# A change to a kernel

A Trainium2 kernel in raw Bass. Each change is traced through the code before it is run; then its result is given, and at the end why.

## The inputs

From the reference program:

~~~python
kernel_name = 'mk_gnn_preln_d2_gnn_r8_15b216'
~~~

The reference program's inputs, by name, type and shape:

~~~text
x: float32 [12500, 128]
src: int32 [400000]
dst: int32 [400000]
edge_attr_64: float32 [400000, 64]
edge_type_8: int32 [400000]
edge_weight1: float32 [400000, 1]
L0_gnn_We1: float32 [320, 32]
L0_gnn_be1: float32 [32]
L0_gnn_We2: float32 [32, 128]
L0_gnn_be2: float32 [128]
L0_gnn_Wn1: float32 [256, 64]
L0_gnn_bn1: float32 [64]
L0_gnn_Wn2: float32 [64, 128]
L0_gnn_bn2: float32 [128]
L1_gnn_W: float32 [8, 128, 128]
L1_gnn_b: float32 [8, 128]
~~~

## The kernel

This version passes the check below. Parts that the changes do not touch are left out, as marked.

~~~python
import concourse.bass as bass
from concourse import mybir
from contextlib import ExitStack
def gnn_two_layers(nc, x, src_t, dst_t, etype_t, weight_t, dst_c, edge_cols,
                   we1, be1, we2, be2, wn1, bn1, wn2, bn2, w_rel, b_rel, out):
    f32, bf16, i32, u32 = mybir.dt.float32, mybir.dt.bfloat16, mybir.dt.int32, mybir.dt.uint32
    ALU, ACT, AX = mybir.AluOpType, mybir.ActivationFunctionType, mybir.AxisListType
    ds = bass.ds
    P = 128
    NPAD, D = x.shape
    TPG = 7
    NG = NPAD // (P * TPG)
    NTILE = NG * TPG
    TC = 4
    CH = TC * P
    NCH = src_t.shape[1] // TC
    NROW = dst_c.shape[0]
    NPAIR = NCH // 2
    SL = 4
    W = 32
    EA = edge_cols.shape[1] // 2
    H1 = we2.shape[0]
    H2 = wn2.shape[0]
    QR = H1 + H2
    R = w_rel.shape[0]
    MAXPASS = (NPAD + W - 1) // W
# ... lines 27 to 32 stand in the diff
    p_tab = nc.dram_tensor("p_tab", [NPAD, H1], f32).ap()
    qr_tab = nc.dram_tensor("qr_tab", [3, NPAD, QR], bf16).ap()
    h_tab = nc.dram_tensor("h_tab", [NPAD, D], f32).ap()
    base_d = nc.dram_tensor("base_d", [QP, QC], f32).ap()
    range_d = nc.dram_tensor("range_d", [QP, QC], f32).ap()
    ctx = ExitStack()
    with ctx:
        def sb(name, shape, dt=f32):
            return ctx.enter_context(nc.sbuf_tensor(name, shape, dt))
        def sem(name):
            return ctx.enter_context(nc.semaphore(name))
        def slot_sems(name, n=SL):
            return [sem(f"{name}{k}") for k in range(n)]
        w_node = sb("w_node", [P, P])
        bias_node = sb("bias_node", [P, P])
        w1_pair = sb("w1_pair", [P, 2, P])
        w2_tile = sb("w2_tile", [P, TC, P])
        wn1_msg = sb("wn1_msg", [P, H2])
        wn2_half = sb("wn2_half", [P, 2, P])
# ... lines 52 to 55 left out
        ident = sb("ident", [P, P])
        fold_tiles = sb("fold_tiles", [P, W])
        iota_i = sb("iota_i", [P, W], i32)
        iota_f = sb("iota_f", [P, W])
        iota_key_i = sb("iota_key_i", [P, R, W], i32)
        iota_key = sb("iota_key", [P, R, W])
        row_i = sb("row_i", [3 * W, 1], i32)
# ... lines 63 to 75 left out
        res = sb("res", [P, NTILE, D])
# ... lines 77 to 85 left out
        pass_i = in_agg(MAXPASS, 1).bitcast(i32)
        pass_f = in_agg(MAXPASS, 1)
        x_in = sb("x_in", [P, 2, TPG, D])
        hT = sb("hT", [P, TPG * P])
        stats = sb("stats", [P, 2, TPG, 6])
        mv = sb("mv", [P, 2, TPG, 2])
# ... lines 92 to 104 left out
        def table_rows(first, n, dt=f32):
# ... lines 106 to 108 left out
        pqr = table_rows(0, P)
        qr_res = table_rows(P, QR)
        qr_hi, qr_mid, qr_lo = (table_rows(P + QR + k * QR // 2, QR, bf16) for k in range(3))
        ea = [in_shared("edges", TC * EA) for s in range(SL)]
        prow = [in_shared("edges", TC * H1).rearrange("p (t o) -> p t o", o=H1) for s in range(SL)]
        msg1_sb, msg2_sb = (in_shared("edges", CH) for _ in range(2))
        rows_place = sb("rows_place", [P, SL * TC * D])
        dst_wide = [rows_place[0:3 * W, s * CH:(s + 1) * CH].bitcast(i32) for s in range(SL)]
        rows = [rows_place[:, s * TC * D:(s + 1) * TC * D].rearrange("p (t d) -> p t d", d=D) for s in range(SL)]
        RW = R * W
        hot_rel = [shared[:, k * TC * RW:(k + 1) * TC * RW].rearrange("p (t n) -> p t n", n=RW) for k in range(2)]
        rel_sums = [x_in[:, k, :, :].rearrange("p j d -> p (j d)")[:, 0:2 * RW].rearrange("p (r c n) -> p r c n", r=R, c=2)
                    for k in range(2)]
        et_w = [sb(f"et_w{s}", [P, TC, R]) for s in range(SL)]
        w_sums = [sb(f"w_sums{k}", [R, 2, W]) for k in range(2)]
        offset = [sb(f"offset{k}", [P, 2 * TC]) for k in range(2)]
        key = [sb(f"key{k}", [P, 2 * TC]) for k in range(2)]
        idx = [sb(f"idx{s}", [P, TC], i32) for s in range(SL)]
        qr_w = [sb(f"qr_w{s}", [3 * W, QR], bf16) for s in range(SL)]
        hot = [sb(f"hot{s}", [P, TC, W]) for s in range(SL)]
        hotT = [sb(f"hotT{s}", [3 * W, CH], bf16) for s in range(2)]
# ... lines 130 to 135 stand in the diff
        node_consts_landed = sem("node_consts_landed")
        dst_landed = sem("dst_landed")
        dstf_landed = sem("dstf_landed")
        zeroed = sem("zeroed")
        ident_set = sem("ident_set")
        ramps_set = sem("ramps_set")
        fold_step = sem("fold_step")
        range_set = sem("range_set")
        range_stored = sem("range_stored")
        range_back = sem("range_back")
        prep_step, edges_set = sem("prep_step"), sem("edges_set")
        ids_landed, weight_landed = sem("ids_landed"), sem("weight_landed")
        passes_set = sem("passes_set")
        x_in_moved = slot_sems("x_in_moved", 2)
        stats_done, aggr_done, eps_added = sem("stats_done"), sem("aggr_done"), sem("eps_added")
        std_done, rstd_done, centred = sem("std_done"), sem("rstd_done"), sem("centred")
        h_done, res_done = sem("h_done"), slot_sems("res_done", 2)
        h_transposed, hT_copied = slot_sems("h_transposed", 2), sem("hT_copied")
        pqr_ready, pqr_biased = sem("pqr_ready"), sem("pqr_biased")
        hi_done, res1_done, mid_done = sem("hi_done"), sem("res1_done"), sem("mid_done")
        lo_done = sem("lo_done")
        p_stored, parts_stored = slot_sems("p_stored", 2), slot_sems("parts_stored", 2)
        agg_staged, agg_transposed = slot_sems("agg_staged", 2), slot_sems("agg_transposed", 2)
        mid_added, mid_centred = slot_sems("mid_added", 2), slot_sems("mid_centred", 2)
        mid_h_done = slot_sems("mid_h_done", 2)
        agg_cleared = sem("agg_cleared")
        out_stored = sem("out_stored")
        fin_even, fin_relu, fin_odd = sem("fin_even"), sem("fin_relu"), sem("fin_odd")
        pass_ready = sem("pass_ready")
        pass_step = sem("pass_step")
        idx_landed, ea_landed = slot_sems("idx_landed"), slot_sems("ea_landed")
        qr_landed, prow_landed = slot_sems("qr_landed"), slot_sems("prow_landed")
        dst_wide_landed = slot_sems("dst_wide_landed")
        h1_summed, h2_summed, hot_built = slot_sems("h1_summed"), slot_sems("h2_summed"), slot_sems("hot_built")
        msg1_summed, msg2_summed = sem("msg1_summed"), sem("msg2_summed")
        tiles_summed, chunk_summed = sem("tiles_summed"), sem("chunk_summed")
        h1_done, msg1_done, h2_done = sem("h1_done"), sem("msg1_done"), sem("h2_done")
        msg2_biased, msg2_done = sem("msg2_biased"), sem("msg2_done")
        tiles_copied, agg_added = sem("tiles_copied"), sem("agg_added")
        idx1_landed, rows_landed = slot_sems("idx1_landed"), slot_sems("rows_landed")
        offsets_set, keys_set, hot1_built = sem("offsets_set"), sem("keys_set"), slot_sems("hot1_built")
# ... lines 177 to 182 stand in the diff
            (w_node[:, H1:2 * H1], we1[D:2 * D, :]),
            (w_node[:, 2 * H1:P], wn1[0:D, :]),
        ]
        bias_node_parts = [
            (bias_node[:, H1:2 * H1], be1.partition_broadcast(P)),
            (bias_node[:, 2 * H1:P], bn1.partition_broadcast(P)),
        ]
        N_NODE_CONST = len(w_node_parts) + len(bias_node_parts)
        edge_consts = [
            (wn1_msg[:, :], wn1[D:2 * D, :]),
            (be2_col[:, :], be2.rearrange("(p o) -> p o", o=1)),
            (w_rel_sb[:, :, :], w_rel.rearrange("r f o -> f r o")),
            (b_rel_sb[:, :], b_rel),
        ] + [(bn2_rep[:, t * D:(t + 1) * D], bn2.partition_broadcast(P)) for t in range(TC)] + [
            (w1_pair[b * EA:(b + 1) * EA, q, (2 * q + b) * H1:(2 * q + b + 1) * H1], we1[2 * D:2 * D + EA, :])
            for q in range(2) for b in range(2)
        ] + [(w2_tile[j * H1:(j + 1) * H1, j, :], we2) for j in range(TC)] \
          + [(wn2_half[a * H2:(a + 1) * H2, a, :], wn2) for a in range(2)]
        N_CONST = len(edge_consts)
        MOVES = 16 * (NG // 2)
        HALVES = ((0, 4), (4, TPG))
        SLOT_USES = [(NCH - s + SL - 1) // SL for s in range(SL)]
        HALF_USES = [(NPAIR + 1) // 2, NPAIR // 2]
        class Chunk:
            def __init__(self, m, quad, u):
                self.m, self.slot, q = m, u % SL, quad + u // SL
                self.i = q * SL + self.slot
                self.turn = m * SLOT_USES[self.slot] + q
                self.n = m * NCH + self.i
        class Pair:
            def __init__(self, m, quad, u):
                quad, self.half = quad + u // 2, u % 2
                self.chunks = [Chunk(m, quad, 2 * self.half + k) for k in range(2)]
                self.turn = m * HALF_USES[self.half] + quad
                self.other_turn = m * HALF_USES[1 - self.half] + quad + self.half
                self.n = m * NPAIR + 2 * quad + self.half
                self.m, self.quad = m, quad
                self.tiles = ds((quad * SL + 2 * self.half) * TC, 2 * TC)
        def paired(m_, eng, step):
            L = (NPAIR - 2) // 2
            at = lambda i, quad=0: Pair(m_, quad + i // 2, i % 2)
            step(at(0), None, at(1))
            with eng.Fori(0, L) as quad:
                for i in range(1, 3):
                    step(at(i, quad), at(i - 1, quad), at(i + 1, quad))
# ... lines 228 to 233 stand in the diff
                self.i = it * 2 + b
                self.n = self.i + phase * NG
                self.turn = it + phase * (NG // 2)
        def lagged(eng, step, phase=0):
            L = (NG - 4) // 2
            at = lambda i, it=0: Group(it + i // 2, i % 2, phase)
            for i in range(3):
                step(at(i), at(i - 1) if i else None, at(i + 1))
            with eng.Fori(0, L) as it:
                for i in range(3, 5):
                    step(at(i, it), at(i - 1, it), at(i + 1, it))
            for i in range(2 * L + 3, NG):
                step(at(i), at(i - 1), at(i + 1) if i + 1 < NG else None)
            step(None, at(NG - 1), None)
        def all_groups(eng, step, phase=0):
            for b in range(2):
                step(Group(0, b, phase))
            with eng.Fori(1, NG // 2) as it:
                for b in range(2):
                    step(Group(it, b, phase))
        def wait_if(eng, semaphore, count):
            if not (isinstance(count, int) and count == 0):
                eng.wait_ge(semaphore, count)
        def all_chunks(eng, m, step):
            with eng.Fori(0, NCH // SL) as quad:
                for u in range(SL):
                    step(Chunk(m, quad, u))
            for u in range(NCH % SL):
                step(Chunk(m, NCH // SL, u))
        def pipelined(m_, eng, step):
            L = (NCH - 3) // SL
            at = lambda i, quad=0: Chunk(m_, quad + i // SL, i % SL)
# ... lines 266 to 273 left out
            step(None, None, at(NCH - 1), None)
        def all_free(eng, *semaphores):
            for semaphore in semaphores:
                eng.nop(nofuse=True).then_inc(semaphore, 1)
        def hold(eng):
            eng.nop(nofuse=True)
        def number_of_passes(eng):
            eng.wait_ge(passes_set, 1)
            return eng.value_load(passes_i[0:1, 0:1], min_val=1, max_val=MAXPASS)
        def window_start(eng, c):
            return eng.value_load(base_i[0:1, ds(c.i, 1)], min_val=0, max_val=TOP)
        def node_rows(t, group):
            return t[ds(group * (TPG * P), TPG * P), :].rearrange("(j p) d -> p j d", p=P)
        def wide(ap, n):
            p, a = ap.shape
            return ap.rearrange("p (a b) -> p a b", b=1).broadcast_to([p, a, n])
# ... lines 290 to 359 stand in the diff
                sp.dma_start(x_in[:, k.b, :, :], node_rows(x, k.i)).then_inc(x_in_moved[k.b], 16)
            load_x(Group(0, 0))
            load_x(Group(0, 1))
            for there, source in w_node_parts:
                sp.dma_start(there, source).then_inc(node_consts_landed, 16)
            sp.wait_ge(zeroed, 1)
            for there, source in bias_node_parts:
                sp.dma_start(there, source).then_inc(node_consts_landed, 16)
            sp.dma_start(dst_rows[:, :, :], dst_c.rearrange("(q k) e -> q k e", q=QP)).then_inc(dst_landed, 16)
            def store_tables(k):
                b = k.b
                sp.wait_ge(pqr_biased, 2 * k.n + 2)
                hold(sp)
                sp.dma_start(node_rows(p_tab, k.i), pqr[b][:, :, 0:H1]).then_inc(p_stored[b], 16)
                sp.wait_ge(lo_done, k.n + 1)
                hold(sp)
                for t, part in enumerate((qr_hi, qr_mid, qr_lo)):
                    sp.dma_start(node_rows(qr_tab[t], k.i), part[b][:, :, :]).then_inc(parts_stored[b], 16)
            def step(k, before):
                sp.wait_ge(res_done[k.b], k.turn + 1)
                hold(sp)
                load_x(Group(k.it + 1, k.b))
                if before:
                    store_tables(before)
            last = NG // 2 - 1
            step(Group(0, 0), None)
            sp.dma_start(dst_f[:, :].bitcast(i32), dst_t).then_inc(dstf_landed, 16)
            step(Group(0, 1), Group(0, 0))
            sp.wait_ge(zeroed, 4)
            for there, source in edge_consts[:N_CONST // 2]:
                sp.dma_start(there, source).then_inc(consts_landed, 16)
            step(Group(1, 0), Group(0, 1))
            for there, source in edge_consts[N_CONST // 2:]:
                sp.dma_start(there, source).then_inc(consts_landed, 16)
# ... lines 394 to 402 left out
            with sp.Fori(1, last - 1) as it:
                piece = ds(it * cols - cols, cols)
                step(Group(it, 1), Group(it, 0))
                sp.dma_start(et_key[:, piece].bitcast(i32), etype_t[:, piece]).then_inc(ids_landed, 16)
# ... lines 407 to 411 left out
            sp.wait_ge(parts_stored[0], 48 * (NG // 2))
            passes = number_of_passes(sp)
            def layer0_pass(m):
                sp.wait_ge(pass_ready, m + 1)
                hold(sp)
                def step(c):
                    s = c.slot
                    sp.wait_ge(h1_summed[s], c.turn + 1)
                    hold(sp)
                    sp.dma_start(idx[s][:, :], src_t[:, ds(c.i * TC, TC)]).then_inc(idx_landed[s], 16)
                    sp.dma_start(ea[s][:, :], edge_cols[ds(c.i, 1), :, :].rearrange("c p n -> (c p) n")).then_inc(ea_landed[s], 16)
                    sp.wait_ge(hot_built[s], c.turn + 1)
                    hold(sp)
                    sp.dma_start(dst_wide[s], dst_c[ds(c.i, 1), :].rearrange("c e -> (c e)").partition_broadcast(3 * W))\
                      .then_inc(dst_wide_landed[s], 16)
                    sp.wait_ge(parts_stored[1], 48 * (NG // 2))
                    start = window_start(sp, c)
                    sp.wait_ge(h2_summed[s], c.turn + 1)
                    hold(sp)
                    sp.dma_start(qr_w[s][:, :], qr_tab[:, ds(start, W), :]).then_inc(qr_landed[s], 16)
                all_chunks(sp, m, step)
            with sp.Fori(0, passes) as m:
                layer0_pass(m)
            with sp.Fori(0, NG // 2) as it:
                for b in range(2):
                    sp.wait_ge(mid_h_done[b], it + 1)
                    hold(sp)
                    sp.dma_start(node_rows(h_tab, it * 2 + b), x_in[:, b, :, :]).then_inc(x_in_moved[b], 16)
            for b in range(2):
# ... lines 441 to 452 stand in the diff
                for b in range(2):
                    g = it * 2 + b
                    if b == 0:
                        sp.wait_ge(fin_even, 2 * it + 2)
                    else:
                        sp.wait_ge(fin_odd, it + 2)
# ... lines 459 to 464 stand in the diff
            def std_of(k):
                act.wait_ge(eps_added, k.n + 1)
                act.activation(std[:, k.b, :], var_eps[:, k.b, :], ACT.Sqrt).then_inc(std_done, 1)
            def step(group, before, after):
                if group:
                    b = group.b
                    act.wait_ge(h_transposed[b], 2 * group.turn + 1)
                    act.activation(hT[:, 0:4 * P], bank[0][:, 0:4 * P], ACT.Copy).then_inc(hT_copied, 1)
                    act.wait_ge(h_transposed[b], 2 * group.turn + 2)
                    act.activation(hT[:, 4 * P:TPG * P], bank[1][:, 0:(TPG - 4) * P], ACT.Copy).then_inc(hT_copied, 1)
                if before:
                    b = before.b
                    act.wait_ge(pqr_biased, 2 * before.n + 2)
                    act.activation(qr_hi[b], pqr[b][:, :, H1:P], ACT.Copy).then_inc(hi_done, 1)
                if after:
                    std_of(after)
                if before:
                    act.wait_ge(res1_done, before.n + 1)
                    act.activation(qr_mid[b], qr_res[b], ACT.Copy).then_inc(mid_done, 1)
# ... lines 484 to 486 left out
            act.activation(dst_f[:, :], dst_f[:, :].bitcast(i32), ACT.Copy).then_inc(edges_set, 1)
            def relu_h2(c):
                act.wait_ge(h2_summed[c.slot], c.turn + 2)
                act.activation(h2_sb[:, :], ps_h2[:, 0:2 * P], ACT.Relu).then_inc(h2_done, 1)
            def copy_tile_sums(c):
                act.wait_ge(tiles_summed, c.n + 1)
                act.activation(tile_sums[:, :], ps_tiles[:, 0:D], ACT.Copy).then_inc(tiles_copied, 1)
# ... lines 494 to 500 left out
            passes = number_of_passes(act)
            def step(c, before, before2, after):
                if before:
                    relu_h2(before)
                if before2:
                    copy_tile_sums(before2)
                if c:
                    relu_msg1(c)
                if before:
                    relu_msg2(before)
            with act.Fori(0, passes) as m:
                pipelined(m, act, step)
            def stage_agg(it, g, b):
                wait_if(act, agg_transposed[b], 2 * it)
                act.activation(agg_group[b][:, :], agg[:, ds(g * (TPG * P), TPG * P)], ACT.Copy).then_inc(agg_staged[b], 1)
            act.wait_ge(agg_added, passes * NCH + 1)
            stage_agg(0, 0, 0)
            def step(group, before, after):
                if after:
                    stage_agg(after.it, after.i, after.b)
                if group:
                    std_of(group)
                if before:
                    b = before.b
                    act.wait_ge(rstd_done, before.n + 1)
                    act.wait_ge(mid_centred[b], before.it + 1)
                    for j in range(TPG):
                        ins = act.activation(x_in[:, b, j, :], x_in[:, b, j, :], ACT.Relu, scale=rstd[:, b, j:j + 1])
                    ins.then_inc(mid_h_done[b], 1)
            lagged(act, step, phase=1)
            act.wait_ge(ids_landed, 16 * (NG // 2 - 3))
            act.activation(et_key[:, :], et_key[:, :].bitcast(i32), ACT.Copy, scale=float(KEY), bias=1.0).then_inc(edges_set, 1)
            def copy_sums(p):
                for k, c in enumerate(p.chunks):
                    if k == 0:
                        act.wait_ge(projected[p.half], p.turn + 1)
                    act.wait_ge(scattered[c.slot], c.turn + 2)
                    act.activation(rel_sums[p.half][:, :, k, :],
                                   bank[c.slot][:, 0:RW].rearrange("p (r n) -> p r n", n=W), ACT.Copy)
                    act.activation(w_sums[p.half][:, k, :], bank[c.slot][0:R, RW:RW + W], ACT.Copy)\
                       .then_inc(sums_copied[c.slot], 1)
# ... lines 542 to 547 left out
            for b in range(2):
                act.wait_ge(pair_added[b], passes * HALF_USES[b] + 1)
            def relu_odd(it):
                act.wait_ge(fin_odd, it + 1)
                for a, (t0, t1) in enumerate(HALVES):
                    act.wait_ge(agg_transposed[1], 2 * (it + NG // 2) + a + 1)
                    act.activation(x_in[:, 1, t0:t1, :], bank[2 + a][:, 0:(t1 - t0) * P].rearrange("p (j d) -> p j d", d=D),
                                   ACT.Relu).then_inc(fin_relu, 1)
# ... lines 556 to 563 left out
        def _(dve):
            all_free(dve, *hot_built, *pair_added)
            def statistics(k, there):
# ... lines 567 to 574 left out
                ins.then_inc(aggr_done, 1)
                dve.wait_ge(aggr_done, k.n + 1)
                dve.tensor_scalar_add(var_eps[:, b, :], mv[:, b, :, 1], EPS).then_inc(eps_added, 1)
# ... lines 578 to 580 left out
            def first_norm(k):
                b = k.b
                dve.wait_ge(x_in_moved[b], 16 * k.turn + 16)
                hold(dve)
                statistics(k, lambda j: x_in[:, b, j, :])
                wait_if(dve, h_transposed[b], 2 * k.turn)
                wait_if(dve, res_done[b], k.turn)
                dve.tensor_tensor(h[b], x_in[:, b, :, :], wide(mv[:, b, :, 0], D), ALU.subtract).then_inc(centred, 1)
# ... lines 589 to 618 left out
            def step(group, before, after):
                if group:
                    first_norm(group)
                if before:
                    add_bias(before)
                if group and isinstance(group.i, int) and group.i == 0:
                    ramps()
                    dve.wait_ge(node_consts_landed, 16 * N_NODE_CONST)
                if group and isinstance(group.i, int) and group.i == 1:
                    least_and_range()
# ... lines 629 to 658 left out
            passes = number_of_passes(dve)
# ... lines 660 to 677 left out
            def step(c, before, before2, after):
                if c:
                    relu_h1(c)
                if after:
                    build_hot(after)
                if before2:
                    add_chunk(before2)
                if before:
                    bias_msg2(before)
# ... lines 687 to 692 left out
            def step(group, before, after):
                if group:
                    b = group.b
                    for a, (t0, t1) in enumerate(HALVES):
                        there = res[:, ds(group.i * TPG + t0, t1 - t0), :]
                        dve.wait_ge(agg_transposed[b], 2 * group.it + a + 1)
                        dve.tensor_tensor(there, there, bank[2 * b + a][:, 0:(t1 - t0) * P].rearrange("p (j d) -> p j d", d=D),
                                          ALU.add).then_inc(mid_added[b], 1)
                    dve.wait_ge(mid_added[b], 2 * group.it + 2)
                    hold(dve)
                    wait_if(dve, mid_centred[b], group.it)
                    hold(dve)
                    statistics(group, lambda j: res[:, ds(group.i * TPG + j, 1), :].rearrange("p j d -> p (j d)"))
                if before:
                    wait_if(dve, mid_h_done[before.b], before.it)
                    hold(dve)
                    reciprocals(before)
# ... lines 710 to 718 left out
            def build_hot1(p):
# ... lines 720 to 723 left out
                for n, c in enumerate(p.chunks):
                    dve.wait_ge(scattered[c.slot], c.turn + 1)
                    match_window(c)
                    for t in range(TC):
                        at = ds(c.i * TC + t, 1)
# ... lines 729 to 734 left out
                for n, c in enumerate(p.chunks):
                    u = c.slot
                    if p.half:
                        dve.wait_ge(scattered[u - 2], p.m * SLOT_USES[u - 2] + p.quad + 2)
                    else:
                        dve.wait_ge(scattered[u + 2], p.m * SLOT_USES[u + 2] + p.quad + 1)
                        dve.wait_ge(scattered[u], c.turn + 1)
# ... lines 742 to 746 left out
            def add_pair(p):
                for n, c in enumerate(p.chunks):
                    start = window_start(dve, c)
                    dve.wait_ge(projected[p.half], p.turn + 2)
                    if n == 0:
                        dve.wait_ge(pair_added[p.half], p.turn + 1)
                        dve.wait_ge(pair_added[1 - p.half], p.other_turn + 1)
                    else:
                        dve.wait_ge(half_added, p.n + 1)
                    dve.tensor_tensor(agg[:, ds(start, W)], agg[:, ds(start, W)], bank[4 + p.half][:, n * W:(n + 1) * W],
                                      ALU.add).then_inc(pair_added[p.half] if n else half_added, 1)
            def step1(pair, before, after):
                if after:
                    build_hot1(after)
                if before:
                    add_pair(before)
# ... lines 763 to 768 left out
            with dve.Fori(0, NG // 2) as it:
                for a, (t0, t1) in enumerate(HALVES):
                    dve.wait_ge(agg_transposed[0], 2 * (it + NG // 2) + a + 1)
                    there = res[:, ds(it * 2 * TPG + t0, t1 - t0), :]
# ... lines 773 to 777 left out
        def _(pe):
            all_free(pe, *h1_summed, *h2_summed, *scattered, *projected)
            pe.wait_ge(ident_set, 2)
# ... lines 781 to 790 left out
            def step(k):
                pe.wait_ge(h_done, k.n + 1)
                wait_if(pe, hT_copied, 2 * k.n)
                for a, (t0, t1) in enumerate(HALVES):
                    for j in range(t0, t1):
                        ins = pe.transpose(bank[a][:, (j - t0) * P:(j - t0 + 1) * P], h[k.b][:, j, :], ident[:, :])
                    ins.then_inc(h_transposed[k.b], 1)
                wait_if(pe, pqr_biased, 2 * k.n)
                for a, (t0, t1) in enumerate(HALVES):
                    pe.wait_ge(hT_copied, 2 * k.n + a + 1)
                    for j in range(t0, t1):
                        ins = pe.matmul(bank[2 + a][:, (j - t0) * P:(j - t0 + 1) * P],
                                        hT[:, j * P:(j + 1) * P], w_node[:, :], start=True, stop=True)
                    ins.then_inc(pqr_ready, 1)
# ... lines 805 to 807 left out
            def sum_h1(c):
                s = c.slot
                pe.wait_ge(ea_landed[s], 16 * c.turn + 16)
                for q in range(2):
                    pe.matmul(ps_h1[:, 0:P], w1_pair[:, q, :], ea[s][:, q * P:(q + 1) * P], start=(q == 0), stop=False)
                pe.wait_ge(qr_landed[s], 16 * c.turn + 16)
                pe.wait_ge(hot_built[s], c.turn + 2)
# ... lines 815 to 817 left out
                pe.wait_ge(prow_landed[s], 16 * TC * c.turn + 16 * TC)
                pe.matmul(ps_h1[:, 0:P], prow[s][:, :, :].rearrange("p t o -> p (t o)"), ident[:, :], start=False, stop=True)\
                  .then_inc(h1_summed[s], 1)
# ... lines 821 to 825 left out
            def sum_h2(c):
                s = c.slot
                pe.wait_ge(msg1_done, c.n + 1)
                for a in range(2):
                    there = ps_h2[a * H2:(a + 1) * H2, 0:2 * P]
# ... lines 831 to 847 left out
            def sum_chunk(c):
                pe.wait_ge(tiles_copied, c.n + 1)
                pe.wait_ge(agg_added, c.n + 1)
                pe.matmul(ps_agg[:, 0:W], tile_sums[:, :], fold_tiles[:, :], start=True, stop=True).then_inc(chunk_summed, 1)
            passes = number_of_passes(pe)
            def step(c, before, before2, after):
                if before:
                    sum_h2(before)
                if c:
                    sum_h1(c)
                if before2:
                    sum_tiles(before2)
                if c:
                    sum_msg1(c)
                if before2:
                    sum_chunk(before2)
                if before:
                    sum_msg2(before)
# ... lines 866 to 878 stand in the diff
                ins.then_inc(scattered[s], 1)
            def project(p):
                for c in p.chunks:
                    pe.wait_ge(sums_copied[c.slot], c.turn + 2)
                pe.wait_ge(pair_added[p.half], p.turn + 1)
                there = bank[4 + p.half][:, 0:2 * W]
                for r in range(R):
                    pe.matmul(there, w_rel_sb[:, r, :], rel_sums[p.half][:, r, :, :].rearrange("p c n -> p (c n)"),
# ... lines 887 to 900 stand in the diff
           L0_gnn_Wn1, L0_gnn_bn1, L0_gnn_Wn2, L0_gnn_bn2, L1_gnn_W, L1_gnn_b):
    import numpy as np
    import concourse.bacc as bacc
    from concourse import mybir
    from concourse.bass_utils import run_bass_kernel_spmd
    nodes, width = x.shape
    edges = src.shape[0]
    group, chunk, tiles, block = 2 * 7 * 128, 512, 4, 2 * 512
    n_pad = -(-nodes // group) * group - nodes
    e_pad = -(-edges // block) * block - edges
    n_chunks = (edges + e_pad) // chunk
    def padded(a, n, value=0):
        a = np.asarray(a)
        return np.concatenate([a, np.full((n,) + a.shape[1:], value, a.dtype)])
    def by_partition(a):
        return np.ascontiguousarray(a.reshape(n_chunks, chunk // tiles, tiles).transpose(1, 0, 2).reshape(chunk // tiles, -1))
# ... lines 917 to 941 left out
~~~

## The check

Each version is built for the chip and then run in the instruction-level simulator with its race detector on. The run must end, and the outputs must be finite and agree with the reference within bounds. A version can fail by a data race, a semaphore race, a deadlock, NaN or inf, wrong values, a read of memory that it has not written, or a refusal by the build. The simulator fills memory that was never written with NaN and refuses most reads of bytes that still belong to an earlier tile. The race detector takes semaphore waits and drains, with what follows from them, as order. Queue order serves between TensorE's matmuls and transposes, except in the row-tile case below; on another engine it does not order a compute instruction's write after an earlier compute instruction's read, whatever the distance. It also counts as data races, when nothing orders them, two engines on one PSUM bank and 32-partition quadrant, reads included; two matmuls from different row tiles of one tiling mode into one bank and quadrant; and two Pool instructions in which different Q7 cores both read or both write the same 16 partitions, the cores being counted from each operand's start partition. A wait on an engine's compute instruction covers its earlier compute instructions. Most reads of SBUF or PSUM bytes last written under another tensor's name are refused, padding included.

## Change 1, to the kernel above

~~~diff
--- before.py
+++ after.py
@@ -27,6 +27,9 @@
     TOP = NPAD - W
     KEY = W + 2
     EPS = 1e-5
+    SUP = 16
+    NSUP = NCH // SUP
+    SINGLE_AT = 13
     assert NG % 2 == 0 and NCH % 2 == 0 and NCH > 2 * SL and TC * H1 == P and 2 * H2 == P and 2 * EA == P and 3 * W <= P
     QP = max(q for q in range(1, P + 1) if NROW % q == 0)
     QC = NROW // QP
@@ -130,6 +133,8 @@
         h1_sb = sb("h1_sb", [P, P])
         h2_sb = sb("h2_sb", [P, 2 * P])
         tile_sums = sb("tile_sums", [P, D])
+        single_rows = h[0][:, 0:2, :]
+        row_ids = h[0][0:1, 2:4, :].bitcast(i32)
         bank = [ctx.enter_context(nc.psum_tensor(f"bank{k}", [P, 512], f32)) for k in range(8)]
         ps_h1, ps_msg1, ps_h2, ps_msg2, ps_tiles, ps_agg = bank[0:6]
         consts_landed = sem("consts_landed")
@@ -177,6 +182,7 @@
         scattered, sums_copied = slot_sems("scattered"), slot_sems("sums_copied")
         projected, half_added, pair_added = slot_sems("projected", 2), sem("half_added"), slot_sems("pair_added", 2)
         pass1_ready, pass1_step = sem("pass1_ready"), sem("pass1_step")
+        row_ids_landed, single_landed = sem("row_ids_landed"), sem("single_landed")
         block = ctx.enter_context(nc.Block())
         w_node_parts = [
             (w_node[:, 0:H1], we1[0:D, :]),
@@ -228,6 +234,27 @@
             for i in range(2 * L + 1, NPAIR):
                 step(at(i), at(i - 1), at(i + 1) if i + 1 < NPAIR else None)
             step(None, at(NPAIR - 1), None)
+        SINGLE_ROWS = [12 if u % 2 == 0 and u < 12 else 8 for u in range(SINGLE_AT)]
+        assert sum(SINGLE_ROWS) == P and NSUP % 2 == 0 and NSUP * SUP + SINGLE_AT < NCH
+        class Single:
+            def __init__(self, m, k, half):
+                self.n, self.half = m * NSUP + k, half
+                self.ids_turn = m * (NSUP + 1) + k
+                self.k = k
+        def superchunks(eng, m, step):
+            with eng.Fori(0, NSUP // 2) as two:
+                for half in range(2):
+                    for u in range(SUP):
+                        step(Chunk(m, two * (2 * SUP // SL) + (half * SUP + u) // SL, u % SL), u, Single(m, two * 2 + half, half))
+            for u in range(NSUP * SUP, NCH):
+                step(Chunk(m, 0, u), None, None)
+        def tiles_gathered(c, u, single):
+            if c.slot != SINGLE_AT % SL:
+                return TC * c.turn + TC
+            before = c.m * (TC * SLOT_USES[c.slot] - NSUP)
+            if single is None:
+                return before + TC * (c.i // SL + 1) - NSUP
+            return before + single.k * (TC * SUP // SL - 1) + (TC * (u // SL + 1) - (u >= SINGLE_AT))
         class Group:
             def __init__(self, it, b, phase=0):
                 self.it, self.b = it, b
@@ -290,70 +317,6 @@
         def tiled(ap, n):
             p, a = ap.shape
             return ap.rearrange("p (b a) -> p b a", b=1).broadcast_to([p, n, a])
-        @block.gpsimd
-        def _(pool):
-            all_free(pool, fin_odd)
-            pool.memset(bias_node[:, 0:H1], 0.0).then_inc(zeroed, 1)
-            pool.memset(w1_pair[:, :, :], 0.0).then_inc(zeroed, 1)
-            pool.memset(w2_tile[:, :, :], 0.0).then_inc(zeroed, 1)
-            pool.memset(wn2_half[:, :, :], 0.0).then_inc(zeroed, 1)
-            pool.iota(iota_i[:, :], [[1, W]], base=0, channel_multiplier=0).then_inc(ramps_set, 1)
-            pool.iota(iota_key_i[:, :, :], [[KEY, R], [1, W]], base=1, channel_multiplier=0).then_inc(ramps_set, 1)
-            for k in range(3):
-                pool.wait_ge(ramps_set, k + 2)
-                pool.iota(row_i[k * W:(k + 1) * W, :], [[0, 1]], base=0, channel_multiplier=1).then_inc(ramps_set, 1)
-            pool.wait_ge(ramps_set, 5)
-            pool.memset(ident[:, :], 0.0).then_inc(ident_set, 1)
-            pool.wait_ge(ident_set, 1)
-            pool.affine_select(out=ident[:, :], in_=ident[:, :], compare_op=ALU.not_equal, fill=1.0, base=0,
-                               pattern=[[-1, P]], channel_multiplier=1).then_inc(ident_set, 1)
-            pool.iota(pass_i[:, :], [[W, MAXPASS]], base=0, channel_multiplier=0).then_inc(ramps_set, 1)
-            def gather(c, table, rows_of, used, idx_there, landed):
-                s = c.slot
-                pool.wait_ge(used[s], c.turn + 1)
-                hold(pool)
-                pool.wait_ge(idx_there[s], 16 * c.turn + 16)
-                hold(pool)
-                for t in range(TC):
-                    pool.indirect_dma_start(
-                        out=rows_of[s][:, t, :], out_offset=None, in_=table,
-                        in_offset=bass.IndirectOffsetOnAxis(ap=idx[s][:, t:t + 1], axis=0),
-                    ).then_inc(landed[s], 16)
-            def step(group, before, after):
-                if group:
-                    b = group.b
-                    pool.wait_ge(x_in_moved[b], 16 * group.turn + 16)
-                    pool.wait_ge(h_done, group.n + 1)
-                    pool.tensor_tensor(res[:, ds(group.i * TPG, TPG), :], h[b], x_in[:, b, :, :], ALU.add).then_inc(res_done[b], 1)
-                if before:
-                    b = before.b
-                    pool.wait_ge(hi_done, before.n + 1)
-                    pool.tensor_tensor(qr_res[b], pqr[b][:, :, H1:P], qr_hi[b], ALU.subtract).then_inc(res1_done, 1)
-                    pool.wait_ge(mid_done, before.n + 1)
-                    pool.tensor_tensor(qr_lo[b], qr_res[b], qr_mid[b], ALU.subtract).then_inc(lo_done, 1)
-            lagged(pool, step)
-            for b in range(2):
-                pool.wait_ge(p_stored[b], 16 * (NG // 2))
-            pool.wait_ge(parts_stored[0], 48 * (NG // 2))
-            passes = number_of_passes(pool)
-            with pool.Fori(0, passes) as m:
-                all_chunks(pool, m, lambda c: gather(c, p_tab, prow, h1_summed, idx_landed, prow_landed))
-            def centre(k):
-                pool.wait_ge(aggr_done, k.n + 1)
-                hold(pool)
-                pool.wait_ge(x_in_moved[k.b], MOVES + 16 * k.it)
-                pool.tensor_tensor(x_in[:, k.b, :, :], res[:, ds(k.i * TPG, TPG), :], wide(mv[:, k.b, :, 0], D), ALU.subtract)\
-                    .then_inc(mid_centred[k.b], 1)
-            all_groups(pool, centre, phase=1)
-            for b in range(2):
-                pool.wait_ge(x_in_moved[b], 2 * MOVES)
-            passes = number_of_passes(pool)
-            with pool.Fori(0, passes) as m:
-                all_chunks(pool, m, lambda c: gather(c, h_tab, rows, scattered, idx1_landed, rows_landed))
-            with pool.Fori(0, NG // 2) as it:
-                pool.wait_ge(fin_relu, 2 * it + 2)
-                there = res[:, ds((it * 2 + 1) * TPG, TPG), :]
-                pool.tensor_tensor(there, there, x_in[:, 1, :, :], ALU.add).then_inc(fin_odd, 1)
         @block.sync
         def _(sp):
             def load_x(k):
@@ -441,12 +404,29 @@
                 sp.wait_ge(x_in_moved[b], 2 * MOVES)
             passes = number_of_passes(sp)
             def layer1_pass(m):
-                def step(c):
+                def load_ids(k, half):
+                    sp.dma_start(row_ids[0:1, half, :], src_t[:, ds((k * SUP + SINGLE_AT) * TC, 1)].rearrange("p o -> o p"),
+                                 allow_slow_non_contiguous=True)\
+                      .then_inc(row_ids_landed, 16)
+                def step(c, u, single):
                     s = c.slot
                     sp.wait_ge(scattered[s], c.turn + 1)
                     hold(sp)
                     sp.dma_start(idx[s][:, :], src_t[:, ds(c.i * TC, TC)]).then_inc(idx1_landed[s], 16)
-                all_chunks(sp, m, step)
+                    if single is None:
+                        return
+                    if u == 0:
+                        sp.wait_ge(row_ids_landed, 16 * single.ids_turn + 16)
+                        hold(sp)
+                        load_ids(single.k + 1, 1 - single.half)
+                    if u < SINGLE_AT:
+                        first, n = sum(SINGLE_ROWS[:u]), SINGLE_ROWS[u]
+                        _, at = nc.values_load_multi_w_load_instructions(
+                            row_ids[0:1, single.half, first:first + n], engines=(sp.engine,), min_val=0, max_val=NPAD - 1)
+                        for p, row in zip(range(first, first + n), at):
+                            sp.dma_start(single_rows[p:p + 1, single.half, :], h_tab[ds(row, 1), :]).then_inc(single_landed, 16)
+                load_ids(0, 0)
+                superchunks(sp, m, step)
             with sp.Fori(0, passes) as m:
                 layer1_pass(m)
             with sp.Fori(0, NG // 2) as it:
@@ -459,6 +439,72 @@
                     hold(sp)
                     sp.dma_start(node_rows(out, g), res[:, ds(g * TPG, TPG), :]).then_inc(out_stored, 16)
             sp.wait_ge(out_stored, 16 * NG)
+        @block.gpsimd
+        def _(pool):
+            all_free(pool, fin_odd)
+            pool.memset(bias_node[:, 0:H1], 0.0).then_inc(zeroed, 1)
+            pool.memset(w1_pair[:, :, :], 0.0).then_inc(zeroed, 1)
+            pool.memset(w2_tile[:, :, :], 0.0).then_inc(zeroed, 1)
+            pool.memset(wn2_half[:, :, :], 0.0).then_inc(zeroed, 1)
+            pool.iota(iota_i[:, :], [[1, W]], base=0, channel_multiplier=0).then_inc(ramps_set, 1)
+            pool.iota(iota_key_i[:, :, :], [[KEY, R], [1, W]], base=1, channel_multiplier=0).then_inc(ramps_set, 1)
+            for k in range(3):
+                pool.wait_ge(ramps_set, k + 2)
+                pool.iota(row_i[k * W:(k + 1) * W, :], [[0, 1]], base=0, channel_multiplier=1).then_inc(ramps_set, 1)
+            pool.wait_ge(ramps_set, 5)
+            pool.memset(ident[:, :], 0.0).then_inc(ident_set, 1)
+            pool.wait_ge(ident_set, 1)
+            pool.affine_select(out=ident[:, :], in_=ident[:, :], compare_op=ALU.not_equal, fill=1.0, base=0,
+                               pattern=[[-1, P]], channel_multiplier=1).then_inc(ident_set, 1)
+            pool.iota(pass_i[:, :], [[W, MAXPASS]], base=0, channel_multiplier=0).then_inc(ramps_set, 1)
+            def gather(c, table, rows_of, used, idx_there, landed, tiles=range(TC)):
+                s = c.slot
+                pool.wait_ge(used[s], c.turn + 1)
+                hold(pool)
+                pool.wait_ge(idx_there[s], 16 * c.turn + 16)
+                hold(pool)
+                for t in tiles:
+                    pool.indirect_dma_start(
+                        out=rows_of[s][:, t, :], out_offset=None, in_=table,
+                        in_offset=bass.IndirectOffsetOnAxis(ap=idx[s][:, t:t + 1], axis=0),
+                    ).then_inc(landed[s], 16)
+            def step(group, before, after):
+                if group:
+                    b = group.b
+                    pool.wait_ge(x_in_moved[b], 16 * group.turn + 16)
+                    pool.wait_ge(h_done, group.n + 1)
+                    pool.tensor_tensor(res[:, ds(group.i * TPG, TPG), :], h[b], x_in[:, b, :, :], ALU.add).then_inc(res_done[b], 1)
+                if before:
+                    b = before.b
+                    pool.wait_ge(hi_done, before.n + 1)
+                    pool.tensor_tensor(qr_res[b], pqr[b][:, :, H1:P], qr_hi[b], ALU.subtract).then_inc(res1_done, 1)
+                    pool.wait_ge(mid_done, before.n + 1)
+                    pool.tensor_tensor(qr_lo[b], qr_res[b], qr_mid[b], ALU.subtract).then_inc(lo_done, 1)
+            lagged(pool, step)
+            for b in range(2):
+                pool.wait_ge(p_stored[b], 16 * (NG // 2))
+            pool.wait_ge(parts_stored[0], 48 * (NG // 2))
+            passes = number_of_passes(pool)
+            with pool.Fori(0, passes) as m:
+                all_chunks(pool, m, lambda c: gather(c, p_tab, prow, h1_summed, idx_landed, prow_landed))
+            def centre(k):
+                pool.wait_ge(aggr_done, k.n + 1)
+                hold(pool)
+                pool.wait_ge(x_in_moved[k.b], MOVES + 16 * k.it)
+                pool.tensor_tensor(x_in[:, k.b, :, :], res[:, ds(k.i * TPG, TPG), :], wide(mv[:, k.b, :, 0], D), ALU.subtract)\
+                    .then_inc(mid_centred[k.b], 1)
+            all_groups(pool, centre, phase=1)
+            for b in range(2):
+                pool.wait_ge(x_in_moved[b], 2 * MOVES)
+            passes = number_of_passes(pool)
+            def step1(c, u, single):
+                gather(c, h_tab, rows, scattered, idx1_landed, rows_landed, range(1 if single and u == SINGLE_AT else 0, TC))
+            with pool.Fori(0, passes) as m:
+                superchunks(pool, m, step1)
+            with pool.Fori(0, NG // 2) as it:
+                pool.wait_ge(fin_relu, 2 * it + 2)
+                there = res[:, ds((it * 2 + 1) * TPG, TPG), :]
+                pool.tensor_tensor(there, there, x_in[:, 1, :, :], ALU.add).then_inc(fin_odd, 1)
         @block.scalar
         def _(act):
             all_free(act, *sums_copied)
@@ -866,13 +912,17 @@
             with pe.Fori(0, passes) as m:
                 pipelined(m, pe, step)
             all_groups(pe, lambda k: transpose_agg(k, k.it, mid_added))
-            def scatter(c):
+            def scatter(c, u, single):
                 s = c.slot
                 pe.wait_ge(hot1_built[s], c.turn + 1)
-                pe.wait_ge(rows_landed[s], 16 * TC * c.turn + 16 * TC)
+                alone = single and u == SINGLE_AT
+                pe.wait_ge(rows_landed[s], 16 * tiles_gathered(c, u, single))
+                if alone:
+                    pe.wait_ge(single_landed, 16 * P * single.n + 16 * P)
                 pe.wait_ge(sums_copied[s], c.turn + 1)
                 for t in range(TC):
-                    pe.matmul(bank[s][:, 0:RW], rows[s][:, t, :], hot_rel[s % 2][:, t, :], start=(t == 0), stop=(t == TC - 1))
+                    there = single_rows[:, single.half, :] if alone and t == 0 else rows[s][:, t, :]
+                    pe.matmul(bank[s][:, 0:RW], there, hot_rel[s % 2][:, t, :], start=(t == 0), stop=(t == TC - 1))
                 for t in range(TC):
                     ins = pe.matmul(bank[s][0:R, RW:RW + W], et_w[s][:, t, :], hot[s][:, t, :],
                                     start=(t == 0), stop=(t == TC - 1))
@@ -887,14 +937,23 @@
                               start=(r == 0), stop=False)
                 pe.matmul(there, b_rel_sb[:, :], w_sums[p.half][:, :, :].rearrange("p c n -> p (c n)"), start=False, stop=True)\
                   .then_inc(projected[p.half], 1)
-            def step1(pair, before, after):
+            def step1(pair, before, u, single):
                 if pair:
-                    for c in pair.chunks:
-                        scatter(c)
+                    for k, c in enumerate(pair.chunks):
+                        scatter(c, u + k if single else None, single)
                 if before:
                     project(before)
+            PAIRS = SUP // 2
             with pe.Fori(0, passes) as m:
-                paired(m, pe, step1)
+                at = lambda i, two=0: Pair(m, two * PAIRS + i // 2, i % 2)
+                step1(at(0), None, 0, Single(m, 0, 0))
+                with pe.Fori(0, NSUP // 2) as two:
+                    for i in range(1, 2 * PAIRS + 1):
+                        ahead, half, u = i // (2 * PAIRS), i // PAIRS % 2, i % PAIRS * 2
+                        step1(at(i, two), at(i - 1, two), u, Single(m, (two + ahead) * 2 + half, half))
+                for i in range(NSUP * PAIRS + 1, NPAIR):
+                    step1(at(i), at(i - 1), None, None)
+                step1(None, at(NPAIR - 1), None, None)
             all_groups(pe, lambda k: transpose_agg(k, k.it + NG // 2, (fin_even, fin_relu)))
     return nc
 def kernel(x, src, dst, edge_attr_64, edge_type_8, edge_weight1, L0_gnn_We1, L0_gnn_be1, L0_gnn_We2, L0_gnn_be2,
~~~

### Trace

1. Hunks in order.
 - Constants: SUP=16, NSUP=NCH//16, SINGLE_AT=13.
 - `single_rows = h[0][:, 0:2, :]` and `row_ids = h[0][0:1, 2:4, :]`, as i32, become new names over `h[0]`.
 - Two single semaphores are added, `row_ids_landed` and `single_landed`.
 - Helpers: SINGLE_ROWS, `Single`, `superchunks`, `tiles_gathered`.
 - The gpsimd block moves after sync. Its `gather` gains a tile range, and its layer-1 loop uses `superchunks`.
 - SP loads ids, reads them into registers, and copies 128 rows of `h_tab` one by one.
 - PE `scatter` takes tile 0 of chunk u=13 from `single_rows`, and the PE pair loop is unrolled by two superchunks.

2. Chunk indices. `Chunk(m, two * 8 + (half * 16 + u) // 4, u % 4)` gives q = 8·two + 4·half + u//4.
 - two=0, half=0, u=13: q=3, slot 1, i=13.
 - two=1, half=1, u=15: q=8+7=15, slot 3, i=63, which is the last chunk of superchunk 3.
 - Tail `Chunk(m, 0, u)` has q=u//4 and i=u.
 The loops visit every chunk once, in order, on SP and Pool alike.

3. PE loop. PAIRS=8.
 - i=1 gives half 0, u=2, chunks 2 and 3.
 - i=8 gives half 1, u=0, quad 4, chunks 16 and 17.
 - i=14 gives u=12, so chunk 13 of that superchunk is k=1 of the pair.
 - i=16 gives ahead=1, half 0, u=0, the first pair of the next two superchunks.
 On the last trip i=16 reaches the first tail pair with single.k=NSUP. The tail then starts at NSUP·8+1. No pair is lost or doubled, and each `before` is the preceding pair.

4. Do the `rows_landed` counts match the Pool's increments? Slot 1 gets 3 gathers at u=13 and 4 otherwise.
 - k=0: u=1 waits for 4, u=5 for 8, u=9 for 12, u=13 for 16−1=15.
 - k=1, u=1: 15+4=19, and the gathers up to there are 4+4+4+3+4=19.
 - Tail pair carrying Single k=NSUP, u=1: 15·NSUP+4. The tail formula 4(4·NSUP+1)−NSUP gives the same.
 - Per pass: 4·SLOT_USES[1]−NSUP.
 The `return before + single.k * (TC * SUP // SL - 1)` line closes the count.

5. Row split: u = 0, 2, 4, 6, 8, 10 carry 12 each, which is 72. The seven others carry 8 each, which is 56. The total is 128, so all partitions of `single_rows[:, half, :]` are written before the PE reads them, provided that the wait means what it says. Row p holds `src_t[p, (16k+13)·4]`, the same index that tile 0 of the chunk would use at partition p. The values are right.

6. Could a row be written while the PE still reads the same half? Half h of superchunk k was last read at chunk 16(k−2)+13 = 16k−19. At u=0 of superchunk k, SP passes `sp.wait_ge(scattered[s], c.turn + 1)`, which means that chunk 16k−4 has finished. A wait on the PE covers its earlier instructions, and 16k−19 is earlier. That reuse is ordered.

7. Ids. `load_ids(0, 0)` increments to 16 and u=0 of k=0 waits for 16. It then issues `load_ids(1, 1)`, and k=1 waits for 32. One id load at a time is in flight within a pass, so that wait is unambiguous. The last prefetch has column (NSUP·16+13)·4, which the assert keeps inside `src_t`. With more than one pass, that prefetch goes to half 0 and the next pass's `load_ids(0, 0)` writes half 0 with no wait on `row_ids_landed` between. The question of a write-write race between the two arises only if `passes` exceeds 1, which depends on the data.
 Overwriting ids of half 0 at k=1, u=0 follows SP's own register reads at k=0, u=12. Those reads supply the row addresses of copies that SP has already issued. No semaphore is in that chain, so it is a lesser doubt.

8. Does `h[0]` lie free in layer 1? Its definition and that of `agg_group` are among the lines left out, so overlap cannot be judged. `single_rows` and `row_ids` are written and read under the same name, and SP starts them after `sp.wait_ge(x_in_moved[b], 2 * MOVES)`, past the middle phase.

9. Can increments other than the intended ones meet the new PE wait? Every row copy does `.then_inc(single_landed, 16)`, on one semaphore for both halves. The PE waits at chunk 16k+13 with `pe.wait_ge(single_landed, 16 * P * single.n + 16 * P)`, which is 2048 for n=0. Take k=0.
 - SP issues the last eight rows at u=12. It then passes u=13, 14 and 15, whose waits need only chunks 9, 10 and 11 scattered, and it issues no rows there.
 - At k=1, u=0, which is chunk 16, slot 0, turn 4, `sp.wait_ge(scattered[0], 5)` needs uses 0 to 3 of slot 0 done, plus the initial one. The last of these is chunk 12.
 - The PE scatters chunk 12 and increments `scattered[0]` before it comes to chunk 13's wait, because the pair runs `for k, c in enumerate(pair.chunks)` in order.
 - So SP can go on through `row_ids_landed` (32, long since landed) and issue twelve rows of superchunk 1, adding up to 192 to `single_landed`, while the PE is still at the wait for 2048.

10. Does anything else hold those twelve back until superchunk 0's rows have landed? SP never waits on `single_landed`. Chunk 12's scatter waits for its own gathers, `hot1_built` and `sums_copied`, none of which covers the row copies of u=12. SP's first wait that follows from chunk 13 is `scattered[1]` at k=1, u=1, one chunk too late.
 The DMA page of the Trainium skill says that copies finish independently on their engines, with no completion order per issuing engine. It also says that two in flight on one semaphore let a threshold pass before the earlier data has landed. The early +15 that a one-engine hardware-generated copy gets from its sequencer makes this worse: each of the twelve can add 15 at once. The value 2048 can therefore be reached with rows of superchunk 0 missing. The wait can be met by different increments.

11. Remaining places. Deadlock: SP's u=12 row copies need only chunk 8 scattered, and the PE's chunk 13 needs only those copies and the three gathers, so progress holds. Operand legality: `single_rows[:, single.half, :]` is a [128,128] f32 SBUF operand, as `rows[s][:, t, :]` is. The twelve registers loaded at a time are a builder matter on which the Trainium skill does not say.

12. Weighing. The shared `single_landed` is structural. It occurs at every superchunk boundary, on one pass, whatever the data, since chunk 12's completion alone releases the next superchunk's increments ahead of chunk 13's wait. The doubt about the id buffer between passes is conditional, and the possible overlap with hidden scratch cannot be seen. If the early wait allowed a stale read, that would be the consequence of the semaphore fault. The forecast is a semaphore race, first at chunk 13 against the row copies issued at chunk 16.

Verdict before the run: it fails with a semaphore race (chance of passing: 12 in 100).

### Result

The version failed with a semaphore race.

~~~text
SemaphoreRace: SP (I-2730) increments semaphore 230:single_landed from 2048 to 2064 and is not ordered after PE (I-9194)'s wait for it >= 2048, which can be met by SP (I-720) (incremented it to 16), SP (I-725) (incremented it to 32), SP (I-730) (incremented it to 48), SP (I-735) (incremented it to 64), SP (I-740) (incremented it to 80), SP (I-745) (incremented it to 96), SP (I-750) (incremented it to 112), SP (I-755) (incremented it to 128), SP (I-760) (incremented it to 144), SP (I-765) (incremented it to 160), SP (I-770) (incremented it to 176), SP (I-775) (incremented it to 192), SP (I-862) (incremented it to 208), SP (I-867) (incremented it to 224), SP (I-872) (incremented it to 240), SP (I-877) (incremented it to 256), SP (I-882) (incremented it to 272), SP (I-887) (incremented it to 288), SP (I-892) (incremented it to 304), SP (I-897) (incremented it to 320), SP (I-1026) (increment
~~~

## Trying a fix

Steps 9 and 10 found it: PE (I-9194) is chunk 13's wait for 2048 on 230:single_landed, and SP (I-2730), from 2048 to 2064, is likely a superchunk 1 row copy. The list of counted increments is cut. Each half needs its own count.

~~~diff
--- before.py
+++ after.py
@@ -183,5 +183,5 @@
         projected, half_added, pair_added = slot_sems("projected", 2), sem("half_added"), slot_sems("pair_added", 2)
         pass1_ready, pass1_step = sem("pass1_ready"), sem("pass1_step")
-        row_ids_landed, single_landed = sem("row_ids_landed"), sem("single_landed")
+        row_ids_landed, single_landed = sem("row_ids_landed"), slot_sems("single_landed", 2)
         block = ctx.enter_context(nc.Block())
         w_node_parts = [
@@ -419,4 +419,5 @@
                         sp.wait_ge(row_ids_landed, 16 * single.ids_turn + 16)
                         hold(sp)
+                    if u == 1:
                         load_ids(single.k + 1, 1 - single.half)
                     if u < SINGLE_AT:
@@ -425,7 +426,8 @@
                             row_ids[0:1, single.half, first:first + n], engines=(sp.engine,), min_val=0, max_val=NPAD - 1)
                         for p, row in zip(range(first, first + n), at):
-                            sp.dma_start(single_rows[p:p + 1, single.half, :], h_tab[ds(row, 1), :]).then_inc(single_landed, 16)
+                            sp.dma_start(single_rows[p:p + 1, single.half, :], h_tab[ds(row, 1), :]).then_inc(single_landed[single.half], 16)
                 load_ids(0, 0)
                 superchunks(sp, m, step)
+                sp.wait_ge(row_ids_landed, 16 * (NSUP + 1) * (m + 1))
             with sp.Fori(0, passes) as m:
                 layer1_pass(m)
@@ -919,5 +921,5 @@
                 pe.wait_ge(rows_landed[s], 16 * tiles_gathered(c, u, single))
                 if alone:
-                    pe.wait_ge(single_landed, 16 * P * single.n + 16 * P)
+                    pe.wait_ge(single_landed[single.half], 8 * P * (single.n - single.half) + 16 * P)
                 pe.wait_ge(sums_copied[s], c.turn + 1)
                 for t in range(TC):
~~~

A half's semaphore gains 2048 per use, and its next use starts only after scattered[0] shows chunk 13's wait passed. The id prefetch moves to u=1, where scattered[1] also covers the earlier id reads, and each pass ends by waiting for its prefetch. One more semaphore is taken. Hidden scratch over h[0] remains the main doubt. Chance of passing: 77 in 100.

The patched version passed the check.

The pass confirms the separate counts: a half's next copies follow a slot wait that covers the PE's read, so the patch cures the fault, though it was not run on a chip. The prefetch at u=1 and the wait ending each pass add order beyond what the message asked for. No run tested either alone.

## Why change 1 failed

For a wait for at least a count of DMA increments, an increment that it did not count must be ordered after the wait, or after the increments that it counted. The twelve copies at chunk 16 were neither. The step from 2048 to 2064 is the 129th increment and superchunk 0 issues 128, so SP (I-2730) is the first of the twelve.

Before the change, chunk 13's tile 0 came by the Pool's gather on `rows_landed[s]`, one semaphore per slot, which the next gather raised only after `scattered[s]` showed the slot's last scatter. The failing version was not run on a chip.

The trace in hindsight. The forecast was right. Steps 9 and 10 decided it, and their counts hold: 128 copies of 16 give 2048, and twelve more add up to 192.

Step 11's "needs only those copies and the three gathers" leaves out chunk 13's printed waits on `hot1_built` and `sums_copied`; its conclusion that progress holds is not touched. Step 10's "each of the twelve can add 15 at once" needs each copy to use one engine. By the Trainium skill's DMA page the engine count is the largest number up to 16 that divides the slowest dimension that is not 1 on both sides, as the instruction carries it; the printed messages do not show how a row is carried. The fault stands without it, since nothing orders the twelve copies after the wait or after the copies that it counts.

Step 8 rested on left-out lines. The passing run met no overlap fault.

Step 7's second point, the last prefetch and the next pass's `load_ids(0, 0)` both writing half 0 when `passes` exceeds 1, has in the patched version an explicit wait between, at the end of each pass. The printed results do not show whether any run had two passes, so that case is not shown by a run. Its lesser doubt, ids overwritten after SP's register reads, no message raised. In the patched version the prefetch waits for `scattered[1]`, which follows the row copies issued after those reads.

To carry over. When DMAs for alternating buffers share a semaphore and a consumer waits for a running total, check whether the producer's next batch can be issued before that wait is met; its own slot wait may cover only the consumer's preceding step. If it can, the total is still safe where the new increments are ordered after all those that the wait counts. One semaphore per buffer, with reuse ordered after the consumer, keeps the count unambiguous.
